# A change to a kernel

A Trainium2 kernel in raw Bass. Each change is traced through the code before it is run; then its result is given, and at the end why.

## The inputs

From the reference program:

~~~python
kernel_name = 'mk_sandwich_d1_jaxref_r8_37ff7d'
~~~

The reference program's inputs, by name, type and shape:

~~~text
L0_attn_x: float32 [2, 1024, 128]
L0_attn_in_proj_w: float32 [512, 128]
L0_attn_conv_w: float32 [256, 4]
L0_attn_conv_b: float32 [256]
L0_attn_x_proj_w: float32 [96, 256]
L0_attn_dt_proj_w: float32 [256, 64]
L0_attn_dt_proj_b: float32 [256]
L0_attn_A_log: float32 [256, 16]
L0_attn_D: float32 [256]
L0_attn_out_proj_w: float32 [128, 256]
L0_attn_c_fc_w: float32 [256, 128]
L0_attn_c_proj_w: float32 [128, 256]
L0_ffn_Ws: float32 [128, 8]
L0_ffn_bs: float32 [8]
L0_ffn_W1: float32 [8, 128, 512]
L0_ffn_b1: float32 [8, 512]
L0_ffn_W2: float32 [8, 512, 128]
L0_ffn_b2: float32 [8, 128]
~~~

## The kernel

This version passes the check below. Parts that the changes do not touch are left out, as marked.

~~~python
from contextlib import ExitStack
import concourse.bass as bass
from concourse import mybir
ALU = mybir.AluOpType
ACT = mybir.ActivationFunctionType
F32 = mybir.dt.float32
BF16 = mybir.dt.bfloat16
I32 = mybir.dt.int32
AX_X = mybir.AxisListType.X
LN_EPS = 1e-05
RMS_EPS = 2.0 ** -23
ONE_BITS = 30
def sandwich_kernel(nc, x, in_w_t, conv_w, conv_b, xp_w_t, dt_w_t, dt_b, a_log, d_skip, out_w_t,
                    fc_w_t, pr_w_t, ws, bs, w1, b1, w2, b2, out):
    B, T, DM = x.shape
    DI = conv_w.shape[0]
    NS = a_log.shape[1]
    TAPS = conv_w.shape[1]
    R = dt_w_t.shape[0]
    E, _, F = w1.shape
    P = 128
    N = B * T
    NT = N // P
    TB = T // P
    CH = 512
    HC = T // CH
    CT = CH // P
    H = DI // P
    XR = R + 2 * NS
    LO = 16
    KSEL = N // E
    SH = KSEL // P
    HI = KSEL // LO
    LOW_HI = P // LO
    FK = F // P
    FH = fc_w_t.shape[1] // P
    RING = 4
    STEP_BITS = 3
    NTHR = 2 ** STEP_BITS - 1
    ROUNDS = ONE_BITS // STEP_BITS
    CLEARED = 48
    NC = B * HC
    NLOADS = 14
    assert E * HI == P and DM == P and H == 2 and HC == 2 and TB == 8 and E * NT == P and SH == 2 and FH == 2 and 2 * NC == 8
    assert NS % RING == 0 and ROUNDS * STEP_BITS == ONE_BITS
    bc_dram = nc.dram_tensor("bc_rows", (B, 2, NS, T), F32, kind="Internal").ap()
    ROW = DM + E
    xb_dram = nc.dram_tensor("ffn_in_rows", (N, ROW), F32, kind="Internal").ap()
    fin_dram = nc.dram_tensor("ffn_sum_rows", (N, DM), F32, kind="Internal").ap()
    with ExitStack() as ctx:
        def sb(name, shape, dt=F32):
            return ctx.enter_context(nc.sbuf_tensor(name, shape, dt))
        def sem(name):
            return ctx.enter_context(nc.semaphore(name))
        win = sb("win", [P, 2 * DI])
        convw = sb("convw", [P, H, TAPS])
        xpw = sb("xpw", [P, H, XR])
# ... lines 58 to 63 left out
        b2r = sb("b2r", [P, E, DM])
# ... lines 65 to 70 left out
        ident = sb("ident", [P, P])
# ... lines 72 to 74 left out
        earlier = sb("earlier_token", [P, P], BF16)
# ... lines 76 to 88 left out
        X = sb("X", [P, NT, DM])
        XA = sb("XA", [P, NT, DM])
        LG = sb("LG", [P, E, NT])
        XC = sb("XC", [P, B, H, T])
        SZ = sb("SZ", [P, B, H, T])
        DT = sb("DT", [P, B, H, T])
        DU = sb("DU", [P, B, H, T])
        DA = sb("DA", [P, 2, H, T])
        DB = sb("DB", [P, RING, H, T])
        BC = sb("BC", [P, RING, 2, T])
        bst = sb("bst", [P, NC, CT, 6])
        mv = sb("mv", [P, NC, CT, 2])
        vv = sb("vv", [P, NC, 2, CT])
        rs = sb("rs", [P, NC, 2, CT])
        DAf = DA[:, :, :, :].rearrange("p r h t -> p (r h t)")
        DBf = DB[:, :, :, :].rearrange("p r h t -> p (r h t)")
        BCf = BC[:, :, :, :].rearrange("p r w t -> p (r w t)")
        def lent(ring, at, *dims):
            n = 1
            for d in dims:
                n *= d
            names = " ".join(f"d{i}" for i in range(len(dims)))
            kw = {f"d{i}": d for i, d in enumerate(dims)}
            v = ring[:, at:at + n]
            return v.rearrange(f"p ({names}) -> p {names}", **kw) if len(dims) > 1 else v
        NX = H * (TAPS - 1 + T)
# ... lines 115 to 118 left out
        tmp1 = [lent(DBf, (2 * b) * H * T, HC, H, CH) for b in range(B)]
        tmp2 = [lent(DBf, (2 * b + 1) * H * T, HC, H, CH) for b in range(B)]
# ... lines 121 to 133 left out
        PT = sb("PT", [P, NT, E])
# ... lines 135 to 147 left out
        BCb = BCf.bitcast(BF16)
        ohh = lent(BCb, 0, NT, E, HI)
        ohl = lent(BCb, NT * E * HI, NT, E, LO)
        ohv = lent(BCb, NT * E * (HI + LO), NT, 2, E, LO)
        reach = lent(DAf.bitcast(BF16), 0, NT, NTHR, E)
        dm = sb("dm", [P, 2, E, LO])
        dv = sb("dv", [P, 2, LO])
        tok = sb("tok", [P, LO])
        spread = sb("spread", [P, LOW_HI, LO])
        idx = sb("idx", [P, E + 2, SH], I32)
        gidx = [sb(f"gidx{i}", [P, SH], I32) for i in range(2)]
        sidx = [sb(f"sidx{i}", [P, SH], I32) for i in range(2)]
        prob = [sb(f"prob{i}", [P, SH]) for i in range(2)]
        w1s = lent(DAf, 1024, 2, F)
        w2s = lent(DAf, 2048, 2, FK, DM)
        xi = [lent(DBf, i * 288, SH, ROW) for i in range(2)]
        xiT = [lent(DBf, 7168 + i * 256, KSEL) for i in range(2)]
        hT = [lent(DBf, 1024 + i * 1024, FK, KSEL) for i in range(2)]
        ost = [lent(DBf, 3072 + i * 256, SH, DM) for i in range(2)]
        NC5 = NT // CT
        bst5 = sb("bst5", [P, NC5, CT, 6])
        mv5 = sb("mv5", [P, NC5, CT, 2])
# ... lines 170 to 174 left out
        PS = ctx.enter_context(nc.psum_tensor("PS", [P, 8, CH], F32))
# ... lines 176 to 182 left out
        s_dtp = sem("dt_product"); s_ex = sem("softplus_parts"); s_e1 = sem("softplus_head"); s_sp = sem("softplus_tail")
# ... lines 184 to 191 left out
        s_xbp = sem("ffn_in_turned"); s_xbt = sem("ffn_in_t"); s_lp = sem("logit_product"); s_lg = sem("logits")
        s_sub = sem("logits_less_max"); s_pe = sem("exp_logits"); s_pr = sem("probs")
        s_cn = sem("counts"); s_ct = sem("counts_summed"); s_rw = sem("row_sums"); s_rt = sem("rows_summed")
        s_gt = [sem(f"gathered{i}") for i in range(2)]
        s_wl = [sem(f"expert_weights{i}") for i in range(2)]
        s_xtu = sem("gathered_turned"); s_xit = sem("gathered_t"); s_hp = sem("w1_product"); s_ge = sem("gelu")
        s_o2 = sem("w2_product"); s_os = sem("expert_out"); s_sc = sem("scattered")
        s_fl = [sem(f"ffn_sum_loaded{i}") for i in range(NC5)]
        s_st5 = sem("ln4_stats"); s_r5 = sem("ln4_scales"); s_res = sem("result"); s_out = sem("stored"); s_pt = sem("probs_by_token"); s_pw = sem("probs_stored"); s_nm = sem("ln4_normed"); s_oh = sem("one_hots"); s_dp = sem("slot_tokens"); s_spd = sem("slot_tokens_spread"); s_ixp = sem("index_product"); s_nb = sem("ln4_shifts")
        s_past = sem("past_a_wait"); s_th = sem("thresholds"); s_gi = sem("gather_indices"); s_si = sem("scatter_indices"); s_v5 = sem("ln4_variances"); s_ab = sem("softplus_abs"); s_eu = sem("softplus_exp")
        convb = vcol[:, NB1:NB1 + 2]
        dtb = vcol[:, NB1 + 2:NB1 + 4]
        dcol = vcol[:, NB1 + 4:NB1 + 6]
# ... lines 205 to 208 left out
        def _(sp):
            for c in range(NC):
                ts = slice(c * CT, (c + 1) * CT)
                sp.dma_start(X[:, ts, :], x_rows[:, ts, :]).then_inc(s_x[c], 16)
                if c == 0:
                    sp.dma_start(win[:, :], in_w_t).then_inc(s_wi, 16)
            loads = [
                (vrows[0:NB1, :], b1.rearrange("e (k p) -> (e k) p", p=P)),
# ... lines 217 to 236 left out
            for b in range(B):
                with sp.Fori(0, NS // RING) as it:
                    s = it * RING
                    for i in range(RING):
                        sp.wait_ge(s_dB, s + (b * NS + i + 1))
                        sp.wait_ge(s_g, s + (b * NS + i + 1))
                        sp.dma_start(BC[:, i, :, :],
                                     bc_dram[b, :, s + i, :].unsqueeze(0).broadcast_to([P, 2, T])
                                     ).then_inc(s_bc[i], 16)
            for c in range(NC):
                sp.wait_ge(s_xb, c + 1)
                sp.dma_start(xb_dram.rearrange("(t p) d -> p t d", p=P)[:, c * CT:(c + 1) * CT, 0:DM],
                             xb[:, c, :, :]).then_inc(s_xw, 16)
            sp.wait_ge(s_pt, 1)
            sp.dma_start(xb_dram.rearrange("(t p) d -> p t d", p=P)[:, :, DM:ROW], PT[:, :, :]).then_inc(s_pw, 16)
            with sp.Fori(0, E // 2) as it:
                e = it * 2
                for u in range(2):
                    sp.wait_ge(s_o2, e + u + 1)
                    sp.dma_start(w1s[:, u, :], w1[e + u, :, :]).then_inc(s_wl[u], 16)
                    sp.dma_start(w2s[:, u, :, :], w2[e + u, :, :].rearrange("(k p) d -> p k d", p=P)
                                 ).then_inc(s_wl[u], 16)
            sp.wait_ge(s_sc, CLEARED + 32 * E)
            for c in range(NC5):
                sp.dma_start(fin[:, c, :, :], fin_dram.rearrange("(t p) d -> p t d", p=P)[:, c * CT:(c + 1) * CT, :]
                             ).then_inc(s_fl[c], 16)
            for c in range(NC5):
                sp.wait_ge(s_res, c + 1)
                sp.dma_start(out_rows[:, c * CT:(c + 1) * CT, :], res[:, c, :, :]).then_inc(s_out, 16)
            sp.wait_ge(s_out, 16 * NC5)
        @block.gpsimd
        def _(pool):
# ... lines 269 to 294 left out
            for t in range(0, NT, 6):
                n = min(6, NT - t)
                pool.dma_start(fin_dram.rearrange("(t p) d -> p t d", p=P)[:, t:t + n, :],
                               zero[:, :].unsqueeze(1).broadcast_to([P, n, DM])).then_inc(s_sc, 16)
            for c in range(NC):
                b, hc = divmod(c, HC)
                n = slice(hc * CH, (hc + 1) * CH)
                pool.wait_ge(s_e1, c + 1)
                pool.tensor_tensor(tmp1[b][:, hc, :, :], DU[:, b, :, n], tmp1[b][:, hc, :, :], ALU.subtract)
                pool.drain()
                pool.wait_ge(s_ex, c + 1)
                pool.tensor_tensor(tmp1[b][:, hc, :, :], tmp1[b][:, hc, :, :], tmp2[b][:, hc, :, :], ALU.add).then_inc(s_sp, 1)
            pool.wait_ge(s_du, HC)
            for b in range(B):
                with pool.Fori(0, NS // RING) as it:
# ... lines 310 to 328 left out
                    pool.tensor_tensor(rs2[:, c, :], vv2[:, c, :], expn[:, 0:CT], ALU.pow).then_inc(scales, 1)
            pool.wait_ge(s_pr, 1)
            pool.tensor_copy(PT[:, :, :], LG[:, :, :].rearrange("p e t -> p t e")).then_inc(s_pt, 1)
            def gather(u, n):
                pool.wait_ge(s_gi, n)
                pool.sem_inc(s_past, 1)
                for j in range(SH):
                    pool.indirect_dma_start(
                        out=xi[u][:, j, :], out_offset=None, in_=xb_dram[:, :],
                        in_offset=bass.IndirectOffsetOnAxis(ap=gidx[u][:, j:j + 1], axis=0)).then_inc(s_gt[u], 16)
            def scatter(e, u):
                pool.wait_ge(s_os, e + (u + 3))
                pool.wait_ge(s_sc, e * 32 + (u * 32 + CLEARED))
                pool.sem_inc(s_past, 1)
                for j in range(SH):
                    pool.indirect_dma_start(
                        out=fin_dram[:, :], out_offset=bass.IndirectOffsetOnAxis(ap=sidx[u][:, j:j + 1], axis=0),
                        in_=ost[u][:, j, :], in_offset=None, compute_op=ALU.add).then_inc(s_sc, 16)
            pool.wait_ge(s_xw, 16 * NC)
            pool.wait_ge(s_sc, CLEARED)
            pool.wait_ge(s_pw, 16)
            for u in range(2):
                gather(u, u + 1)
            with pool.Fori(0, E // 2 - 1) as it:
                e = it * 2
                for u in range(2):
                    gather(u, e + (u + 3))
                for u in range(2):
                    scatter(e, u)
            for u in range(2):
                scatter(E - 2, u)
            for c in range(NT // CT):
                pool.wait_ge(s_st5, c + 1)
                pool.tensor_scalar(vv5[:, c, :], mv5[:, c, :, 1], LN_EPS, None, ALU.add).then_inc(s_v5, 1)
                pool.wait_ge(s_v5, c + 1)
                pool.tensor_tensor(rs5[:, c, :], vv5[:, c, :], expn[:, 0:CT], ALU.pow).then_inc(s_r5, 1)
        @block.scalar
        def _(act):
            act.sem_inc(s_xit, 2)
            act.sem_inc(s_ge, 2)
            for c in range(NC):
                act.wait_ge(s_xtp, c + 1)
                act.copy(xnT[:, c, :], PS[:, 2 * c, :]).then_inc(s_xt, 1)
            for c in range(NC):
                b, hc = divmod(c, HC)
# ... lines 374 to 377 left out
            for c in range(NC):
                b, hc = divmod(c, HC)
                n = slice(hc * CH, (hc + 1) * CH)
                act.wait_ge(s_zp, c + 1)
                act.activation(SZ[:, b, :, n], PS[:, 2 * c:2 * c + 2, :], ACT.Silu).then_inc(s_z, 1)
            for c in range(NC):
                b, hc = divmod(c, HC)
# ... lines 385 to 389 left out
            for c in range(NC):
                act.wait_ge(s_dbp, c + 1)
                act.copy(dbl[0:XR, c, :], PS[0:XR, 2 * c, :]).then_inc(s_db, 1)
            for c in range(NC):
                b, hc = divmod(c, HC)
                n = slice(hc * CH, (hc + 1) * CH)
                act.wait_ge(s_dtp, c + 1)
                for h in range(H):
                    act.activation(tmp2[b][:, hc, h, :], PS[:, 2 * c + h, :], ACT.Abs, bias=dtb[:, h:h + 1])
                    last = act.activation(DT[:, b, h, n], PS[:, 2 * c + h, :], ACT.Relu, bias=dtb[:, h:h + 1])
                last.then_inc(s_ab, 1)
            act.activation(aexp[:, :, :], alog[:, :, :], ACT.Exp).then_inc(s_ae, 1)
            for c in range(NC):
                b, hc = divmod(c, HC)
                n = slice(hc * CH, (hc + 1) * CH)
                act.wait_ge(s_ab, c + 1)
                act.activation(DU[:, b, :, n], tmp2[b][:, hc, :, :], ACT.Exp, scale=-1.0).then_inc(s_eu, 1)
            for c in range(NC):
                b, hc = divmod(c, HC)
                n = slice(hc * CH, (hc + 1) * CH)
                act.wait_ge(s_eu, c + 1)
                act.activation(tmp2[b][:, hc, :, :], DU[:, b, :, n], ACT.Ln, bias=1.0).then_inc(s_ex, 1)
            act.wait_ge(s_an, 1)
            act.wait_ge(s_bw, 16 * NC)
            act.wait_ge(s_du, HC)
            for b in range(B):
                with act.Fori(0, NS // RING) as it:
# ... lines 417 to 429 left out
            for c in range(NC):
                act.wait_ge(s_htp, c + 1)
                act.copy(hnT[:, c, :], PS[:, 2 * c + 1, :]).then_inc(s_ht, 1)
            for c in range(NC):
                act.wait_ge(s_fp, c + 1)
                act.activation(rel[:, c, :, :], PS[:, 2 * c:2 * c + 2, :], ACT.Relu).then_inc(s_re, 1)
            for c in range(NC):
                act.wait_ge(s_xbp, c + 1)
                act.copy(xbT[:, c, :], PS[:, 2 * c + 1, :]).then_inc(s_xbt, 1)
            act.wait_ge(s_sub, 1)
            act.activation(LG[:, :, :], LG[:, :, :], ACT.Exp).then_inc(s_pe, 1)
            with act.Fori(0, E // 2) as it:
                e = it * 2
                for u in range(2):
                    act.wait_ge(s_xtu, e + (u + 1))
                    act.copy(xiT[u][:, :], PS[:, 2 + u, 0:KSEL]).then_inc(s_xit, 1)
                for u in range(2):
                    act.wait_ge(s_hp, e + (u + 1))
                    act.wait_ge(s_o2, e + (u + 1))
                    for k in range(FK):
                        last = act.activation(hT[u][:, k, :], PS[:, 4 + 2 * u + k // 2, (k % 2) * KSEL:(k % 2 + 1) * KSEL],
                                              ACT.Gelu_apprx_tanh, bias=vcol[:, bass.ds(e * FK + (u * FK + k), 1)])
                    last.then_inc(s_ge, 1)
            for c in range(NC5):
                act.wait_ge(s_nb, c + 1)
                act.wait_ge(s_r5, c + 1)
                for j in range(CT):
# ... lines 457 to 460 left out
        def _(dve):
# ... lines 462 to 477 left out
            def layer_stats(rows, c, done):
                for j in range(CT):
                    dve.bn_stats(bst[:, c, j, :], rows(j))
                dve.drain()
                for j in range(CT):
                    last = dve.bn_aggr(mv[:, c, j, :], bst[:, c, j, :])
                last.then_inc(done, 1)
# ... lines 485 to 490 left out
                    last = dve.tensor_scalar(xn[:, c, j, :], X[:, c * CT + j, :], mv[:, c, j, 0:1],
                                             rs[:, c, 1, j:j + 1], ALU.subtract, ALU.mult)
                last.then_inc(s_xn, 1)
            for t in range(NT):
                c, j = divmod(t, CT)
                dve.tensor_scalar(XA[:, t, :], X[:, t, :], mv[:, c, j, 0:1], rs[:, c, 0, j:j + 1], ALU.subtract, ALU.mult)
            dve.wait_ge(s_vt, 1)
            dve.tensor_copy(vcol[:, :], PS[:, 7, 0:NB1 + 6]).then_inc(s_vc, 1)
            dve.wait_ge(s_vc, 1)
# ... lines 500 to 514 left out
                    if k < TAPS - 1:
                        dve.drain()
                last.then_inc(s_cv, 1)
            dve.wait_ge(s_ae, 1)
            dve.tensor_scalar(aneg[:, :, :], aexp[:, :, :], -1.0, None, ALU.mult).then_inc(s_an, 1)
            for c in range(NC):
                b, hc = divmod(c, HC)
                n = slice(hc * CH, (hc + 1) * CH)
                dve.wait_ge(s_eu, c + 1)
                dve.tensor_scalar(tmp1[b][:, hc, :, :], DU[:, b, :, n], 1.0, -1.0, ALU.add, ALU.add).then_inc(s_e1, 1)
            for c in range(NC):
                b, hc = divmod(c, HC)
                n = slice(hc * CH, (hc + 1) * CH)
                dve.wait_ge(s_sp, c + 1)
                dve.tensor_tensor(tmp1[b][:, hc, :, :], tmp1[b][:, hc, :, :], DU[:, b, :, n], ALU.min)
                dve.drain()
                dve.tensor_tensor(DT[:, b, :, n], DT[:, b, :, n], tmp1[b][:, hc, :, :], ALU.add)
                dve.drain()
                dve.tensor_tensor(DU[:, b, :, n], DT[:, b, :, n], XC[:, b, :, n], ALU.mult).then_inc(s_du, 1)
            for b in range(B):
                with dve.Fori(0, NS // RING) as it:
# ... lines 536 to 629 left out
            def ranks(tile_totals, among_tile):
                dve.tensor_copy(tot[:, :, :], tile_totals)
                dve.drain()
                dve.tensor_tensor_scan(flat(run[:, :, :]), flat(fresh[:, :, :]), flat(tot[:, :, :]), 0.0, ALU.mult, ALU.add)
                dve.drain()
                dve.tensor_tensor(rank[:, :, :], run[:, :, :], tot[:, :, :], ALU.subtract)
                dve.drain()
                dve.tensor_tensor(rank[:, :, :], rank[:, :, :], among_tile, ALU.add)
                dve.drain()
# ... lines 639 to 669 left out
            dve.tensor_tensor(ohv[:, :, 1, :, :].rearrange("p t e l -> p t (e l)"),
                              ohl[:, :, :, :].rearrange("p t e l -> p t (e l)"),
                              iota_b[:, 0:NT].unsqueeze(2).broadcast_to([P, NT, E * LO]), ALU.mult).then_inc(s_oh, 1)
            dve.wait_ge(s_dp, 1)
            dve.tensor_tensor(dm[:, :, :, :].rearrange("p v e l -> p v e l"),
# ... lines 675 to 681 left out
            dve.tensor_tensor(spread[:, :, :], tok[:, :].unsqueeze(1).broadcast_to([P, LOW_HI, LO]),
                              of_slot8[:, :].unsqueeze(2).broadcast_to([P, LOW_HI, LO]), ALU.mult).then_inc(s_spd, 1)
            dve.wait_ge(s_ixp, 1)
            dve.memset(idx[:, E:E + 2, :], 0)
            dve.tensor_copy(idx[:, 0:E, :].rearrange("p e j -> p (e j)"), PS[:, 3, 0:E * SH])
            dve.drain()
            for u in range(2):
                dve.tensor_copy(gidx[u][:, :], idx[:, u, :]).then_inc(s_gi, 1)
            with dve.Fori(0, E // 2) as it:
                e = it * 2
                for u in range(2):
                    dve.wait_ge(s_xtu, e + (u + 1))
                    dve.tensor_copy(prob[u][:, :], xi[u][:, :, bass.ds(e + (DM + u), 1)].rearrange("p j o -> p (j o)"))
                    dve.drain()
                    dve.tensor_copy(gidx[u][:, :], idx[:, e + (u + 2), :]).then_inc(s_gi, 1)
                for u in range(2):
                    dve.wait_ge(s_o2, e + (u + 3))
                    dve.wait_ge(s_sc, e * 32 + (u * 32 + CLEARED - 32))
                    for j in range(SH):
                        dve.tensor_tensor(ost[u][:, j, :], PS[:, u, j * DM:(j + 1) * DM], b2r[:, e + u, :], ALU.add)
                    dve.tensor_copy(sidx[u][:, :], idx[:, e + u, :])
                    dve.drain()
                    for j in range(SH):
                        last = dve.tensor_scalar(ost[u][:, j, :], ost[u][:, j, :], prob[u][:, j:j + 1],
                                                 None, ALU.mult)
                    last.then_inc(s_os, 1)
            for c in range(NC5):
                dve.wait_ge(s_fl[c], 16)
# ... lines 710 to 715 left out
            for c in range(NC5):
                dve.wait_ge(s_r5, c + 1)
                dve.scalar_tensor_tensor(nb5[:, c, :], mv5[:, c, :, 0], -1.0, rs5[:, c, :], ALU.mult, ALU.mult).then_inc(s_nb, 1)
            for c in range(NC5):
                dve.wait_ge(s_nm, c + 1)
                dve.tensor_tensor(res[:, c, :, :], fin[:, c, :, :], XA[:, c * CT:(c + 1) * CT, :], ALU.add).then_inc(s_res, 1)
        @block.tensor
        def _(pe):
# ... lines 724 to 745 left out
                    last = pe.matmul(PS[:, 2 * c + h, :], win[:, DI + h * P:DI + (h + 1) * P], xnT[:, c, :],
                                     start=True, stop=True)
                last.then_inc(s_zp, 1)
            for c in range(NC):
                b, hc = divmod(c, HC)
                n = slice(hc * CH, (hc + 1) * CH)
                pe.wait_ge(s_xc, c + 1)
                for h in range(H):
                    last = pe.matmul(PS[0:XR, 2 * c, :], xpw[:, h, :], XC[:, b, h, n], start=(h == 0), stop=(h == H - 1))
                last.then_inc(s_dbp, 1)
            for c in range(NC):
                pe.wait_ge(s_db, c + 1)
                for h in range(H):
                    last = pe.matmul(PS[:, 2 * c + h, :], dtw[:, h * P:(h + 1) * P], dbl[0:R, c, :],
                                     start=True, stop=True)
                last.then_inc(s_dtp, 1)
            pe.wait_ge(s_dd, 1)
            for c in range(NC):
                b, hc = divmod(c, HC)
                pe.wait_ge(s_ab, c + 1)
                for h in range(H):
                    pe.matmul(PS[:, 2 * c + h, :], diagd[:, h, :], XC[:, b, h, hc * CH:(hc + 1) * CH],
                              start=True, stop=False, skip_group_check=True)
            for b in range(B):
# ... lines 770 to 826 left out
            for k in range(2):
                pe.matmul(PS[:, 6, k * P:(k + 1) * P], ones_b[:, :], flat(ge[:, k, :, :]), start=True, stop=True)
            pe.matmul(PS[:, 6, 2 * P:3 * P], earlier[:, :], flat(ge[:, 1, :, :]), start=True, stop=True).then_inc(s_rt, 1)
            pe.wait_ge(s_rw, 2)
            pe.matmul(PS[:, 5, 0:P], ones_b[:, :], flat(sel[:, :, :]), start=True, stop=True)
            pe.matmul(PS[:, 5, P:2 * P], earlier[:, :], flat(sel[:, :, :]), start=True, stop=True).then_inc(s_rt, 1)
            pe.wait_ge(s_oh, 1)
            for t in range(NT):
# ... lines 835 to 837 left out
            pe.wait_ge(s_spd, 1)
            pe.matmul(PS[:, 3, 0:E * SH], spread[:, :, :].rearrange("p a l -> p (a l)"),
                      of_half[:, :, :].rearrange("p e j -> p (e j)"), start=True, stop=True).then_inc(s_ixp, 1)
            with pe.Fori(0, E // 2) as it:
                e = it * 2
                for u in range(2):
                    pe.wait_ge(s_gt[u], e * 16 + 32)
                    pe.wait_ge(s_xit, e + (u + 1))
                    for j in range(SH):
                        last = pe.transpose(PS[:, 2 + u, j * P:(j + 1) * P], xi[u][:, j, 0:DM], ident[:, :])
                    last.then_inc(s_xtu, 1)
                for u in range(2):
                    pe.wait_ge(s_xit, e + (u + 3))
                    pe.wait_ge(s_wl[u], e * 16 + 32)
                    pe.wait_ge(s_ge, e + (u + 1))
                    for k in range(FK):
                        last = pe.matmul(PS[:, 4 + 2 * u + k // 2, (k % 2) * KSEL:(k % 2 + 1) * KSEL],
                                         w1s[:, u, k * P:(k + 1) * P], xiT[u][:, :], start=True, stop=True)
                    last.then_inc(s_hp, 1)
                for u in range(2):
                    pe.wait_ge(s_ge, e + (u + 3))
                    pe.wait_ge(s_os, e + (u + 1))
                    for j in range(SH):
                        o = PS[:, u, j * DM:(j + 1) * DM]
                        for k in range(FK):
                            last = pe.matmul(o, hT[u][:, k, j * P:(j + 1) * P], w2s[:, u, k, :],
                                             start=(k == 0), stop=(k == FK - 1))
                    last.then_inc(s_o2, 1)
_INS = ["x", "in_proj_w", "conv_w", "conv_b", "x_proj_w", "dt_proj_w", "dt_proj_b", "A_log", "D", "out_proj_w",
        "c_fc_w", "c_proj_w"]
_TURNED = {"in_proj_w", "x_proj_w", "dt_proj_w", "out_proj_w", "c_fc_w", "c_proj_w"}
_FFN = ["Ws", "bs", "W1", "b1", "W2", "b2"]
def kernel(**inputs):
# ... lines 871 to 876 left out
    for name in ["L0_attn_" + n for n in _INS] + ["L0_ffn_" + n for n in _FFN]:
# ... lines 878 to 882 left out
        args.append(nc.dram_tensor(f"in_{name}_dram", a.shape, _mybir.dt.from_np(a.dtype), kind="ExternalInput").ap())
    out = nc.dram_tensor("out_0_dram", inputs["L0_attn_x"].shape, _mybir.dt.float32, kind="ExternalOutput").ap()
# ... lines 885 to 888 left out
~~~

## The check

Each version is built for the chip and then run in the instruction-level simulator with its race detector on. The run must end, and the outputs must be finite and agree with the reference within bounds. A version can fail by a data race, a semaphore race, a deadlock, NaN or inf, wrong values, a read of memory that it has not written, or a refusal by the build. The simulator fills memory that was never written with NaN and refuses most reads of bytes that still belong to an earlier tile.

## Change 1, to the kernel above

~~~diff
--- before.py
+++ after.py
@@ -35,11 +35,13 @@
     FK = F // P
     FH = fc_w_t.shape[1] // P
     RING = 4
+    XP = 4
     STEP_BITS = 3
     NTHR = 2 ** STEP_BITS - 1
     ROUNDS = ONE_BITS // STEP_BITS
     CLEARED = 48
     NC = B * HC
+    TAILS = 3
     NLOADS = 14
     assert E * HI == P and DM == P and H == 2 and HC == 2 and TB == 8 and E * NT == P and SH == 2 and FH == 2 and 2 * NC == 8
     assert NS % RING == 0 and ROUNDS * STEP_BITS == ONE_BITS
@@ -149,21 +151,18 @@
         ohh = lent(BCb, 0, NT, E, HI)
         ohl = lent(BCb, NT * E * HI, NT, E, LO)
         ohv = lent(BCb, NT * E * (HI + LO), NT, 2, E, LO)
-        reach = lent(DAf.bitcast(BF16), 0, NT, NTHR, E)
+        reach = lent(BCb, 2 * 6144, NT, NTHR, E)
         dm = sb("dm", [P, 2, E, LO])
         dv = sb("dv", [P, 2, LO])
         tok = sb("tok", [P, LO])
         spread = sb("spread", [P, LOW_HI, LO])
-        idx = sb("idx", [P, E + 2, SH], I32)
-        gidx = [sb(f"gidx{i}", [P, SH], I32) for i in range(2)]
-        sidx = [sb(f"sidx{i}", [P, SH], I32) for i in range(2)]
-        prob = [sb(f"prob{i}", [P, SH]) for i in range(2)]
-        w1s = lent(DAf, 1024, 2, F)
-        w2s = lent(DAf, 2048, 2, FK, DM)
-        xi = [lent(DBf, i * 288, SH, ROW) for i in range(2)]
-        xiT = [lent(DBf, 7168 + i * 256, KSEL) for i in range(2)]
-        hT = [lent(DBf, 1024 + i * 1024, FK, KSEL) for i in range(2)]
-        ost = [lent(DBf, 3072 + i * 256, SH, DM) for i in range(2)]
+        idx = sb("idx", [P, E, SH], I32)
+        w1s = lent(DAf, 0, XP, F)
+        w2s = lent(DAf, XP * F, XP, FK, DM)
+        xi = [lent(DBf, i * SH * ROW, SH, ROW) for i in range(XP)]
+        hT = [lent(DBf, 2048 + i * 1024, FK, KSEL) for i in range(2)]
+        ost = [lent(DBf, 4096 + i * 256, SH, DM) for i in range(2)]
+        xiT = [lent(DBf, 4608 + i * 256, KSEL) for i in range(2)]
         NC5 = NT // CT
         bst5 = sb("bst5", [P, NC5, CT, 6])
         mv5 = sb("mv5", [P, NC5, CT, 2])
@@ -192,13 +191,13 @@
         s_xbp = sem("ffn_in_turned"); s_xbt = sem("ffn_in_t"); s_lp = sem("logit_product"); s_lg = sem("logits")
         s_sub = sem("logits_less_max"); s_pe = sem("exp_logits"); s_pr = sem("probs")
         s_cn = sem("counts"); s_ct = sem("counts_summed"); s_rw = sem("row_sums"); s_rt = sem("rows_summed")
-        s_gt = [sem(f"gathered{i}") for i in range(2)]
-        s_wl = [sem(f"expert_weights{i}") for i in range(2)]
+        s_gt = [sem(f"gathered{i}") for i in range(XP)]
+        s_wl = [sem(f"expert_weights{i}") for i in range(XP)]
         s_xtu = sem("gathered_turned"); s_xit = sem("gathered_t"); s_hp = sem("w1_product"); s_ge = sem("gelu")
         s_o2 = sem("w2_product"); s_os = sem("expert_out"); s_sc = sem("scattered")
         s_fl = [sem(f"ffn_sum_loaded{i}") for i in range(NC5)]
         s_st5 = sem("ln4_stats"); s_r5 = sem("ln4_scales"); s_res = sem("result"); s_out = sem("stored"); s_pt = sem("probs_by_token"); s_pw = sem("probs_stored"); s_nm = sem("ln4_normed"); s_oh = sem("one_hots"); s_dp = sem("slot_tokens"); s_spd = sem("slot_tokens_spread"); s_ixp = sem("index_product"); s_nb = sem("ln4_shifts")
-        s_past = sem("past_a_wait"); s_th = sem("thresholds"); s_gi = sem("gather_indices"); s_si = sem("scatter_indices"); s_v5 = sem("ln4_variances"); s_ab = sem("softplus_abs"); s_eu = sem("softplus_exp")
+        s_th = sem("thresholds"); s_idx = sem("indices"); s_v5 = sem("ln4_variances"); s_ab = sem("softplus_abs"); s_vm = sem("softplus_max"); s_eu = sem("softplus_exp")
         convb = vcol[:, NB1:NB1 + 2]
         dtb = vcol[:, NB1 + 2:NB1 + 4]
         dcol = vcol[:, NB1 + 4:NB1 + 6]
@@ -247,15 +246,17 @@
                 sp.wait_ge(s_xb, c + 1)
                 sp.dma_start(xb_dram.rearrange("(t p) d -> p t d", p=P)[:, c * CT:(c + 1) * CT, 0:DM],
                              xb[:, c, :, :]).then_inc(s_xw, 16)
+            def load_expert(e):
+                sp.dma_start(w1s[:, e % XP, :], w1[e, :, :]).then_inc(s_wl[e % XP], 16)
+                sp.dma_start(w2s[:, e % XP, :, :], w2[e, :, :].rearrange("(k p) d -> p k d", p=P)
+                             ).then_inc(s_wl[e % XP], 16)
+            for e in range(XP):
+                load_expert(e)
             sp.wait_ge(s_pt, 1)
             sp.dma_start(xb_dram.rearrange("(t p) d -> p t d", p=P)[:, :, DM:ROW], PT[:, :, :]).then_inc(s_pw, 16)
-            with sp.Fori(0, E // 2) as it:
-                e = it * 2
-                for u in range(2):
-                    sp.wait_ge(s_o2, e + u + 1)
-                    sp.dma_start(w1s[:, u, :], w1[e + u, :, :]).then_inc(s_wl[u], 16)
-                    sp.dma_start(w2s[:, u, :, :], w2[e + u, :, :].rearrange("(k p) d -> p k d", p=P)
-                                 ).then_inc(s_wl[u], 16)
+            for e in range(XP, E):
+                sp.wait_ge(s_o2, 2 + e - XP + 1)
+                load_expert(e)
             sp.wait_ge(s_sc, CLEARED + 32 * E)
             for c in range(NC5):
                 sp.dma_start(fin[:, c, :, :], fin_dram.rearrange("(t p) d -> p t d", p=P)[:, c * CT:(c + 1) * CT, :]
@@ -296,7 +297,7 @@
                 n = min(6, NT - t)
                 pool.dma_start(fin_dram.rearrange("(t p) d -> p t d", p=P)[:, t:t + n, :],
                                zero[:, :].unsqueeze(1).broadcast_to([P, n, DM])).then_inc(s_sc, 16)
-            for c in range(NC):
+            for c in range(TAILS):
                 b, hc = divmod(c, HC)
                 n = slice(hc * CH, (hc + 1) * CH)
                 pool.wait_ge(s_e1, c + 1)
@@ -329,34 +330,29 @@
                     pool.tensor_tensor(rs2[:, c, :], vv2[:, c, :], expn[:, 0:CT], ALU.pow).then_inc(scales, 1)
             pool.wait_ge(s_pr, 1)
             pool.tensor_copy(PT[:, :, :], LG[:, :, :].rearrange("p e t -> p t e")).then_inc(s_pt, 1)
-            def gather(u, n):
-                pool.wait_ge(s_gi, n)
-                pool.sem_inc(s_past, 1)
+            def gather(e):
                 for j in range(SH):
                     pool.indirect_dma_start(
-                        out=xi[u][:, j, :], out_offset=None, in_=xb_dram[:, :],
-                        in_offset=bass.IndirectOffsetOnAxis(ap=gidx[u][:, j:j + 1], axis=0)).then_inc(s_gt[u], 16)
-            def scatter(e, u):
-                pool.wait_ge(s_os, e + (u + 3))
-                pool.wait_ge(s_sc, e * 32 + (u * 32 + CLEARED))
-                pool.sem_inc(s_past, 1)
+                        out=xi[e % XP][:, j, :], out_offset=None, in_=xb_dram[:, :],
+                        in_offset=bass.IndirectOffsetOnAxis(ap=idx[:, e, j:j + 1], axis=0)).then_inc(s_gt[e % XP], 16)
+            def scatter(e):
+                pool.wait_ge(s_os, 2 + e + 1)
+                pool.wait_ge(s_sc, CLEARED + e * 32)
                 for j in range(SH):
                     pool.indirect_dma_start(
-                        out=fin_dram[:, :], out_offset=bass.IndirectOffsetOnAxis(ap=sidx[u][:, j:j + 1], axis=0),
-                        in_=ost[u][:, j, :], in_offset=None, compute_op=ALU.add).then_inc(s_sc, 16)
+                        out=fin_dram[:, :], out_offset=bass.IndirectOffsetOnAxis(ap=idx[:, e, j:j + 1], axis=0),
+                        in_=ost[e % 2][:, j, :], in_offset=None, compute_op=ALU.add).then_inc(s_sc, 16)
             pool.wait_ge(s_xw, 16 * NC)
             pool.wait_ge(s_sc, CLEARED)
             pool.wait_ge(s_pw, 16)
-            for u in range(2):
-                gather(u, u + 1)
-            with pool.Fori(0, E // 2 - 1) as it:
-                e = it * 2
-                for u in range(2):
-                    gather(u, e + (u + 3))
-                for u in range(2):
-                    scatter(e, u)
-            for u in range(2):
-                scatter(E - 2, u)
+            pool.wait_ge(s_idx, 1)
+            for e in range(XP):
+                gather(e)
+            for e in range(E):
+                scatter(e)
+                if e + XP < E:
+                    pool.wait_ge(s_gt[e % XP], 32)
+                    gather(e + XP)
             for c in range(NT // CT):
                 pool.wait_ge(s_st5, c + 1)
                 pool.tensor_scalar(vv5[:, c, :], mv5[:, c, :, 1], LN_EPS, None, ALU.add).then_inc(s_v5, 1)
@@ -390,25 +386,22 @@
             for c in range(NC):
                 act.wait_ge(s_dbp, c + 1)
                 act.copy(dbl[0:XR, c, :], PS[0:XR, 2 * c, :]).then_inc(s_db, 1)
-            for c in range(NC):
-                b, hc = divmod(c, HC)
-                n = slice(hc * CH, (hc + 1) * CH)
-                act.wait_ge(s_dtp, c + 1)
-                for h in range(H):
-                    act.activation(tmp2[b][:, hc, h, :], PS[:, 2 * c + h, :], ACT.Abs, bias=dtb[:, h:h + 1])
-                    last = act.activation(DT[:, b, h, n], PS[:, 2 * c + h, :], ACT.Relu, bias=dtb[:, h:h + 1])
-                last.then_inc(s_ab, 1)
             act.activation(aexp[:, :, :], alog[:, :, :], ACT.Exp).then_inc(s_ae, 1)
-            for c in range(NC):
-                b, hc = divmod(c, HC)
-                n = slice(hc * CH, (hc + 1) * CH)
-                act.wait_ge(s_ab, c + 1)
-                act.activation(DU[:, b, :, n], tmp2[b][:, hc, :, :], ACT.Exp, scale=-1.0).then_inc(s_eu, 1)
-            for c in range(NC):
-                b, hc = divmod(c, HC)
-                n = slice(hc * CH, (hc + 1) * CH)
-                act.wait_ge(s_eu, c + 1)
-                act.activation(tmp2[b][:, hc, :, :], DU[:, b, :, n], ACT.Ln, bias=1.0).then_inc(s_ex, 1)
+            for b in range(B):
+                for hc in range(HC):
+                    act.wait_ge(s_dtp, b * HC + hc + 1)
+                    for h in range(H):
+                        last = act.activation(tmp2[b][:, hc, h, :], PS[:, 2 * (b * HC + hc) + h, :], ACT.Abs,
+                                              bias=dtb[:, h:h + 1])
+                    last.then_inc(s_ab, 1)
+                for hc in range(HC):
+                    n = slice(hc * CH, (hc + 1) * CH)
+                    act.wait_ge(s_ab, b * HC + hc + 1)
+                    act.activation(DU[:, b, :, n], tmp2[b][:, hc, :, :], ACT.Exp, scale=-1.0).then_inc(s_eu, 1)
+                for hc in range(HC):
+                    n = slice(hc * CH, (hc + 1) * CH)
+                    act.wait_ge(s_eu, b * HC + hc + 1)
+                    act.activation(tmp2[b][:, hc, :, :], DU[:, b, :, n], ACT.Ln, bias=1.0).then_inc(s_ex, 1)
             act.wait_ge(s_an, 1)
             act.wait_ge(s_bw, 16 * NC)
             act.wait_ge(s_du, HC)
@@ -438,18 +431,27 @@
                 act.copy(xbT[:, c, :], PS[:, 2 * c + 1, :]).then_inc(s_xbt, 1)
             act.wait_ge(s_sub, 1)
             act.activation(LG[:, :, :], LG[:, :, :], ACT.Exp).then_inc(s_pe, 1)
-            with act.Fori(0, E // 2) as it:
-                e = it * 2
-                for u in range(2):
+            with act.Fori(0, E // XP) as it:
+                e = it * XP
+                def take_turned(u):
                     act.wait_ge(s_xtu, e + (u + 1))
-                    act.copy(xiT[u][:, :], PS[:, 2 + u, 0:KSEL]).then_inc(s_xit, 1)
-                for u in range(2):
+                    act.copy(xiT[u % 2][:, :], PS[:, 2 + u % 2, 0:KSEL]).then_inc(s_xit, 1)
+                def gelu(u):
                     act.wait_ge(s_hp, e + (u + 1))
                     act.wait_ge(s_o2, e + (u + 1))
                     for k in range(FK):
-                        last = act.activation(hT[u][:, k, :], PS[:, 4 + 2 * u + k // 2, (k % 2) * KSEL:(k % 2 + 1) * KSEL],
+                        last = act.activation(hT[u % 2][:, k, :],
+                                              PS[:, 4 + 2 * (u % 2) + k // 2, (k % 2) * KSEL:(k % 2 + 1) * KSEL],
                                               ACT.Gelu_apprx_tanh, bias=vcol[:, bass.ds(e * FK + (u * FK + k), 1)])
                     last.then_inc(s_ge, 1)
+                take_turned(0)
+                take_turned(1)
+                gelu(0)
+                take_turned(2)
+                gelu(1)
+                take_turned(3)
+                gelu(2)
+                gelu(3)
             for c in range(NC5):
                 act.wait_ge(s_nb, c + 1)
                 act.wait_ge(s_r5, c + 1)
@@ -491,9 +493,6 @@
                     last = dve.tensor_scalar(xn[:, c, j, :], X[:, c * CT + j, :], mv[:, c, j, 0:1],
                                              rs[:, c, 1, j:j + 1], ALU.subtract, ALU.mult)
                 last.then_inc(s_xn, 1)
-            for t in range(NT):
-                c, j = divmod(t, CT)
-                dve.tensor_scalar(XA[:, t, :], X[:, t, :], mv[:, c, j, 0:1], rs[:, c, 0, j:j + 1], ALU.subtract, ALU.mult)
             dve.wait_ge(s_vt, 1)
             dve.tensor_copy(vcol[:, :], PS[:, 7, 0:NB1 + 6]).then_inc(s_vc, 1)
             dve.wait_ge(s_vc, 1)
@@ -515,20 +514,46 @@
                     if k < TAPS - 1:
                         dve.drain()
                 last.then_inc(s_cv, 1)
+            for t in range(NT):
+                c, j = divmod(t, CT)
+                dve.tensor_scalar(XA[:, t, :], X[:, t, :], mv[:, c, j, 0:1], rs[:, c, 0, j:j + 1], ALU.subtract, ALU.mult)
+            def parts(c):
+                b, hc = divmod(c, HC)
+                n = slice(hc * CH, (hc + 1) * CH)
+                dve.wait_ge(s_ab, c + 1)
+                for h in range(H):
+                    last = dve.tensor_scalar(DT[:, b, h, n], PS[:, 2 * c + h, :], dtb[:, h:h + 1], 0.0, ALU.add, ALU.max)
+                last.then_inc(s_vm, 1)
+            def log_argument(c):
+                b, hc = divmod(c, HC)
+                dve.wait_ge(s_eu, c + 1)
+                dve.tensor_scalar(tmp1[b][:, hc, :, :], DU[:, b, :, hc * CH:(hc + 1) * CH], 1.0, -1.0,
+                                  ALU.add, ALU.add).then_inc(s_e1, 1)
+            parts(0)
+            parts(1)
+            log_argument(0)
+            parts(2)
+            log_argument(1)
+            parts(3)
             dve.wait_ge(s_ae, 1)
             dve.tensor_scalar(aneg[:, :, :], aexp[:, :, :], -1.0, None, ALU.mult).then_inc(s_an, 1)
+            log_argument(2)
+            log_argument(3)
             for c in range(NC):
                 b, hc = divmod(c, HC)
                 n = slice(hc * CH, (hc + 1) * CH)
-                dve.wait_ge(s_eu, c + 1)
-                dve.tensor_scalar(tmp1[b][:, hc, :, :], DU[:, b, :, n], 1.0, -1.0, ALU.add, ALU.add).then_inc(s_e1, 1)
-            for c in range(NC):
-                b, hc = divmod(c, HC)
-                n = slice(hc * CH, (hc + 1) * CH)
-                dve.wait_ge(s_sp, c + 1)
-                dve.tensor_tensor(tmp1[b][:, hc, :, :], tmp1[b][:, hc, :, :], DU[:, b, :, n], ALU.min)
-                dve.drain()
-                dve.tensor_tensor(DT[:, b, :, n], DT[:, b, :, n], tmp1[b][:, hc, :, :], ALU.add)
+                tail = tmp1[b][:, hc, :, :]
+                if c < TAILS:
+                    dve.wait_ge(s_sp, c + 1)
+                else:
+                    dve.tensor_tensor(tail, DU[:, b, :, n], tail, ALU.subtract)
+                    dve.wait_ge(s_ex, c + 1)
+                    dve.drain()
+                    dve.tensor_tensor(tail, tail, tmp2[b][:, hc, :, :], ALU.add)
+                    dve.drain()
+                dve.tensor_tensor(tail, tail, DU[:, b, :, n], ALU.min)
+                dve.drain()
+                dve.tensor_tensor(DT[:, b, :, n], DT[:, b, :, n], tail, ALU.add)
                 dve.drain()
                 dve.tensor_tensor(DU[:, b, :, n], DT[:, b, :, n], XC[:, b, :, n], ALU.mult).then_inc(s_du, 1)
             for b in range(B):
@@ -682,28 +707,18 @@
             dve.tensor_tensor(spread[:, :, :], tok[:, :].unsqueeze(1).broadcast_to([P, LOW_HI, LO]),
                               of_slot8[:, :].unsqueeze(2).broadcast_to([P, LOW_HI, LO]), ALU.mult).then_inc(s_spd, 1)
             dve.wait_ge(s_ixp, 1)
-            dve.memset(idx[:, E:E + 2, :], 0)
-            dve.tensor_copy(idx[:, 0:E, :].rearrange("p e j -> p (e j)"), PS[:, 3, 0:E * SH])
-            dve.drain()
-            for u in range(2):
-                dve.tensor_copy(gidx[u][:, :], idx[:, u, :]).then_inc(s_gi, 1)
-            with dve.Fori(0, E // 2) as it:
-                e = it * 2
-                for u in range(2):
-                    dve.wait_ge(s_xtu, e + (u + 1))
-                    dve.tensor_copy(prob[u][:, :], xi[u][:, :, bass.ds(e + (DM + u), 1)].rearrange("p j o -> p (j o)"))
-                    dve.drain()
-                    dve.tensor_copy(gidx[u][:, :], idx[:, e + (u + 2), :]).then_inc(s_gi, 1)
-                for u in range(2):
+            dve.tensor_copy(idx[:, :, :].rearrange("p e j -> p (e j)"), PS[:, 3, 0:E * SH]).then_inc(s_idx, 1)
+            with dve.Fori(0, E // XP) as it:
+                e = it * XP
+                for u in range(XP):
                     dve.wait_ge(s_o2, e + (u + 3))
                     dve.wait_ge(s_sc, e * 32 + (u * 32 + CLEARED - 32))
-                    for j in range(SH):
-                        dve.tensor_tensor(ost[u][:, j, :], PS[:, u, j * DM:(j + 1) * DM], b2r[:, e + u, :], ALU.add)
-                    dve.tensor_copy(sidx[u][:, :], idx[:, e + u, :])
+                    dve.tensor_tensor(ost[u % 2][:, :, :], PS[:, u % 2, 0:SH * DM].rearrange("p (j d) -> p j d", j=SH),
+                                      b2r[:, e + u, :].unsqueeze(1).broadcast_to([P, SH, DM]), ALU.add)
                     dve.drain()
                     for j in range(SH):
-                        last = dve.tensor_scalar(ost[u][:, j, :], ost[u][:, j, :], prob[u][:, j:j + 1],
-                                                 None, ALU.mult)
+                        last = dve.tensor_scalar(ost[u % 2][:, j, :], ost[u % 2][:, j, :],
+                                                 xi[u][:, j, bass.ds(e + (DM + u), 1)], None, ALU.mult)
                     last.then_inc(s_os, 1)
             for c in range(NC5):
                 dve.wait_ge(s_fl[c], 16)
@@ -746,23 +761,32 @@
                     last = pe.matmul(PS[:, 2 * c + h, :], win[:, DI + h * P:DI + (h + 1) * P], xnT[:, c, :],
                                      start=True, stop=True)
                 last.then_inc(s_zp, 1)
-            for c in range(NC):
-                b, hc = divmod(c, HC)
-                n = slice(hc * CH, (hc + 1) * CH)
+            def x_dbl(c):
+                b, hc = divmod(c, HC)
                 pe.wait_ge(s_xc, c + 1)
+                pe.wait_ge(s_z, c + 1)
                 for h in range(H):
-                    last = pe.matmul(PS[0:XR, 2 * c, :], xpw[:, h, :], XC[:, b, h, n], start=(h == 0), stop=(h == H - 1))
+                    last = pe.matmul(PS[0:XR, 2 * c, :], xpw[:, h, :], XC[:, b, h, hc * CH:(hc + 1) * CH],
+                                     start=(h == 0), stop=(h == H - 1))
                 last.then_inc(s_dbp, 1)
-            for c in range(NC):
+            def dt(c):
                 pe.wait_ge(s_db, c + 1)
                 for h in range(H):
                     last = pe.matmul(PS[:, 2 * c + h, :], dtw[:, h * P:(h + 1) * P], dbl[0:R, c, :],
                                      start=True, stop=True)
                 last.then_inc(s_dtp, 1)
+            x_dbl(0)
+            x_dbl(1)
+            dt(0)
+            x_dbl(2)
+            dt(1)
+            x_dbl(3)
+            dt(2)
+            dt(3)
             pe.wait_ge(s_dd, 1)
             for c in range(NC):
                 b, hc = divmod(c, HC)
-                pe.wait_ge(s_ab, c + 1)
+                pe.wait_ge(s_vm, c + 1)
                 for h in range(H):
                     pe.matmul(PS[:, 2 * c + h, :], diagd[:, h, :], XC[:, b, h, hc * CH:(hc + 1) * CH],
                               start=True, stop=False, skip_group_check=True)
@@ -838,31 +862,42 @@
             pe.wait_ge(s_spd, 1)
             pe.matmul(PS[:, 3, 0:E * SH], spread[:, :, :].rearrange("p a l -> p (a l)"),
                       of_half[:, :, :].rearrange("p e j -> p (e j)"), start=True, stop=True).then_inc(s_ixp, 1)
-            with pe.Fori(0, E // 2) as it:
-                e = it * 2
-                for u in range(2):
-                    pe.wait_ge(s_gt[u], e * 16 + 32)
+            with pe.Fori(0, E // XP) as it:
+                e = it * XP
+                def turn(u):
+                    pe.wait_ge(s_gt[u], e * (32 // XP) + 32)
                     pe.wait_ge(s_xit, e + (u + 1))
                     for j in range(SH):
-                        last = pe.transpose(PS[:, 2 + u, j * P:(j + 1) * P], xi[u][:, j, 0:DM], ident[:, :])
+                        last = pe.transpose(PS[:, 2 + u % 2, j * P:(j + 1) * P], xi[u][:, j, 0:DM], ident[:, :])
                     last.then_inc(s_xtu, 1)
-                for u in range(2):
+                def first_product(u):
                     pe.wait_ge(s_xit, e + (u + 3))
-                    pe.wait_ge(s_wl[u], e * 16 + 32)
+                    pe.wait_ge(s_wl[u], e * (32 // XP) + 32)
                     pe.wait_ge(s_ge, e + (u + 1))
                     for k in range(FK):
-                        last = pe.matmul(PS[:, 4 + 2 * u + k // 2, (k % 2) * KSEL:(k % 2 + 1) * KSEL],
-                                         w1s[:, u, k * P:(k + 1) * P], xiT[u][:, :], start=True, stop=True)
+                        last = pe.matmul(PS[:, 4 + 2 * (u % 2) + k // 2, (k % 2) * KSEL:(k % 2 + 1) * KSEL],
+                                         w1s[:, u, k * P:(k + 1) * P], xiT[u % 2][:, :], start=True, stop=True)
                     last.then_inc(s_hp, 1)
-                for u in range(2):
+                def second_product(u):
                     pe.wait_ge(s_ge, e + (u + 3))
                     pe.wait_ge(s_os, e + (u + 1))
                     for j in range(SH):
-                        o = PS[:, u, j * DM:(j + 1) * DM]
                         for k in range(FK):
-                            last = pe.matmul(o, hT[u][:, k, j * P:(j + 1) * P], w2s[:, u, k, :],
-                                             start=(k == 0), stop=(k == FK - 1))
+                            last = pe.matmul(PS[:, u % 2, j * DM:(j + 1) * DM], hT[u % 2][:, k, j * P:(j + 1) * P],
+                                             w2s[:, u, k, :], start=(k == 0), stop=(k == FK - 1))
                     last.then_inc(s_o2, 1)
+                turn(0)
+                turn(1)
+                first_product(0)
+                first_product(1)
+                turn(2)
+                second_product(0)
+                turn(3)
+                second_product(1)
+                first_product(2)
+                first_product(3)
+                second_product(2)
+                second_product(3)
 _INS = ["x", "in_proj_w", "conv_w", "conv_b", "x_proj_w", "dt_proj_w", "dt_proj_b", "A_log", "D", "out_proj_w",
         "c_fc_w", "c_proj_w"]
 _TURNED = {"in_proj_w", "x_proj_w", "dt_proj_w", "out_proj_w", "c_fc_w", "c_proj_w"}
~~~

### Trace

1. The diff in order.
   - `XP = 4` and `TAILS = 3` are added.
   - `reach` moves from DA to BC; `idx` shrinks to E; `gidx`, `sidx`, `prob` go; `w1s`, `w2s`, `xi` become four deep; `hT`, `ost`, `xiT` move inside DB.
   - `s_gt`, `s_wl` become four each; `s_past`, `s_gi`, `s_si` go; `s_idx`, `s_vm` come.
   - SP: weight loads are unrolled, four of them ahead of `s_pt`.
   - Pool: softplus tails for three chunks only; gathers and scatters are unrolled and read `idx`.
   - ACT: Relu leaves, softplus goes per batch, `aexp` moves up, experts go by four.
   - DVE: the XA loop moves after the convolution; `parts` and `log_argument` are added; the last tail runs here; the expert loop reads `xi` as a scalar.
   - PE: `x_dbl` and `dt` interleave, the D products wait on `s_vm`, and the expert products are reordered.

2. Sizes. SH = 2 and `E * NT == P` with KSEL = N/E = 256 give N = 2048, E = 8, NT = 16; HC = 2 gives T = 1024. The PSUM indices and the old layouts fit FK = 4, F = 512. DAf has 4096 words: `w1s` 0..2048, `w2s` 2048..4096, full but inside. DBf has 8192: `xi` 4*272 = 1088, `hT` 2048..4096, `ost` 4096..4608, `xiT` 4608..5120. These are disjoint. BCb has 16384 elements; the one-hots end at 8192 and `reach` covers 12288..13184. Other lent views (lines 115 to 147) are partly left out.

3. Do the early weight loads hit live DA data? They follow `sp.wait_ge(s_xb, c + 1)` for c = 3, after the state scan and its consumers. The one printed later user of DA, `reach`, has left it. Any hidden lent view of DA is not shown. Gathers follow `s_idx`, so the printed routing steps precede every new `xi`, `hT`, `ost` and `xiT` write.

4. PE front part. Order: x0 x1 d0 x2 d1 x3 d2 d3. `x_dbl(c)` overwrites bank 2c after `s_z` and `s_xc`. `dt(c)` writes 2c and 2c+1 after `s_db >= c+1`, when ACT has copied the bank. ACT copies four chunks in order; copy 3 needs x3, which needs d1, which needs copy 1. No cycle arises.

5. Softplus on ACT and DVE. ACT runs Abs 0, 1, Exp 0, 1, Ln 0, 1, then batch 1. `parts(c)` reads banks 2c, 2c+1 after `s_ab >= c+1`, raised after both Abs, so the two engines do not meet in a bank. PE overwrites those banks only after `s_vm`, which DVE raises after its read. DVE order p0 p1 l0 p2 l1 p3 l2 l3 needs `s_eu` at 1, 2, 3, 4, and no ACT step waits on those DVE results. DT is now written and added to on DVE, with drains between.

6. Is `alog` ordered before the earlier `aexp`? Its load and wait lines are left out. The preceding copy waits `s_dbp >= 4`, raised by x3, which follows d1 on PE; PE waits for loads made before `dt` are still covered.

7. The tails. Pool handles c = 0, 1, 2 and DVE waits `s_sp` to 3, matching three increments. For c = 3, DVE subtracts DU minus the log argument; `log_argument(3)` lies many drained instructions earlier. Then it waits `s_ex >= 4`, drains, adds `tmp2`, drains, takes the minimum. DU is overwritten last, after Ln read it. Pool used to read `tmp2[1]` itself. Could a later DB ring write now catch DVE's read? `tmp1[1]` is slot 2 and `tmp2[1]` slot 3. The ring writer's lines are partly left out. DVE already read `tmp1[1]` in chunk 3 before; the new `tmp2` read comes earlier in that chunk than the final `tmp1` read, so an order protecting slot 2 also protects slot 3 if the writer fills slots in sequence.

8. Moved XA loop. DVE reads X, `mv`, `rs` after the convolution instead of before. Printed lines do not rewrite these in between; later statistics come from DVE afterwards.

9. Gathers. Can `xi[0]` be replaced too soon? `gather(4)` follows `scatter(0)`, which waits `s_os >= 3`: the initial 2 implied by the counts plus expert 0. DVE raises it after its probability reads, themselves after `s_o2`, after PE's transposes. Expert 3 fills slot 3, expert 7 reuses it after `s_os >= 6`. `s_gt[u]` is awaited at 32, then `4 * 8 + 32 = 64`; Pool waits 32 before raising it again, so no partial sum mixes. The Trainium skill's DMA page says only the full count means landing, and two DMAs of 16 give 32.

10. Weights. `s_wl[u]` is awaited at 32 and 64. Load 4 waits `s_o2 >= 3`, expert 0's second product; load 7 waits 6, expert 3's. Each reused slot has been read.

11. Expert pipeline. PE: t0 t1 f0 f1 t2 s0 t3 s1 f2 f3 s2 s3. ACT: tt0 tt1 g0 tt2 g1 tt3 g2 g3. t2 needs `s_xit >= 3`, which tt0 supplies. g1 stands behind tt2, which needs t2, already before s0; s1 needs g1. tt3 needs t3, before s1. g2 needs f2 and `s_o2 >= 3`; g3 needs 4. Trip two: t4 needs gather 4, hence expert 0's output, independent of s2. No cycle.

12. Reuse in that pipeline. tt2 overwrites `xiT[0]` after g0 saw f0. tt4 follows g2. `hT[0]` for g2 needs s0. Banks 4 to 7 are guarded by `s_ge >= n+1`, banks 2 and 3 by `s_xit`, banks 0 and 1 by `s_os >= n+1`. `idx` is copied from bank 3 before any gather, so t1 comes later.

13. Scatter and DVE. `scatter(e)` waits 48 + 32e, serialising accumulates. DVE expert n waits 16 + 32n, meaning scatter n-2 has landed before `ost[n % 2]` is rewritten; n = 7 gives 240 = 48 + 6*32. Does the sum have a legal form? One PSUM input and one broadcast SBUF input are allowed. The scalar `xi[u][:, j, bass.ds(...)]` is `[P, 1]` fp32, columns 128 to 135 of a 136 row; a dynamic scalar column is also used by ACT's bias. A drain precedes the multiply.

14. Removed `s_past` increments had no printed waiter; `s_gi` waiters left with them. `idx` without its zero tail is indexed only 0..7. The net growth is three semaphores.

15. No printed line yields a fault. The riskiest new access is DVE reading probabilities from `xi[u]` while Pool refills that slot; `pool.wait_ge(s_os, 2 + e + 1)` closes it. The residue is hidden lent views and the ring writer. A pass is expected.

Verdict before the run: it passes the check (chance of passing: 83 in 100).

### Result

The version passed the check.

## Why change 1 passed

A near version failed with a data race:

~~~text
PsumBankConflict: PSUM bank conflict (core 0): Activation READ(PS) and the earlier DVE READ(PS) both use PSUM bank 0, partitions 0-31, and nothing orders them: the earlier instruction is DVE instruction #119 and engine Activation is only synchronized with DVE instructions through #102.
Prior Instruction I-1133 : DVE TensorScalarPtr wait:S[dt_product]>=1 out=[dt.float32@DT_set:[[4096, 128], [1, 512]]] in=[dt.float32@PS_set:[[4096, 128], [1, 512]], dt.float32@vcol_set+34:[[38, 128], [1, 1]], 0] op0=AluOpType.add reverse0=False op1=AluOpType.max reverse1=False apply_transpose=False is_tensor_scalar_addr=False is_scalar_tensor_tensor=False is_tensor_tensor_scan=False negate_second_output=False 
[cut]
~~~

From that version to this one:

~~~diff
--- before.py
+++ after.py
@@ -521,5 +521,5 @@
                 b, hc = divmod(c, HC)
                 n = slice(hc * CH, (hc + 1) * CH)
-                dve.wait_ge(s_dtp, c + 1)
+                dve.wait_ge(s_ab, c + 1)
                 for h in range(H):
                     last = dve.tensor_scalar(DT[:, b, h, n], PS[:, 2 * c + h, :], dtb[:, h:h + 1], 0.0, ALU.add, ALU.max)
@@ -787,5 +787,4 @@
             for c in range(NC):
                 b, hc = divmod(c, HC)
-                pe.wait_ge(s_ab, c + 1)
                 pe.wait_ge(s_vm, c + 1)
                 for h in range(H):
~~~

The tightest place is the new DVE read in `parts`. Both ACT's Abs and DVE's `tensor_scalar(DT[...], PS[:, 2 * c + h, :], ...)` read banks 2c and 2c+1. The rule, from the Trainium skill's PSUM page and from the message alike: two engines may not access one bank and quadrant at once, reads against reads included.

`dve.wait_ge(s_ab, c + 1)` keeps it right. ACT raises `s_ab` on the last of chunk c's H Abs instructions, so both Abs reads are over before DVE begins.

The near version had `dve.wait_ge(s_dtp, c + 1)` there. ACT's Abs waits on `s_dtp` too, so one dt product released both engines. The message shows this: the prior DVE TensorScalarPtr carries `wait:S[dt_product]>=1`, adds and takes the max into DT, and conflicts with an Activation read in bank 0. That Activation is not printed; it is likely Abs of chunk 0, h = 0.

With DVE behind `s_ab`, `s_vm >= c + 1` implies `s_ab >= c + 1`, so PE could drop its own `s_ab` wait before the D products overwrite the banks. By the same page the near version could collide on a chip, if the two reads overlap in time (not run).

The trace in hindsight. The forecast was right. Step 5 decided it: "`parts(c)` reads banks 2c, 2c+1 after `s_ab >= c+1`, raised after both Abs", the very line that differs in the near version; it also has PE overwrite only after `s_vm`. Steps 3, 6, 7 and 8 rest partly on left-out lines: hidden lent views, the `alog` load and its wait, the DB ring writer, and hidden writers of X, `mv` and `rs`. The pass settles those doubts for the simulator only. Step 15 gave the riskiest place to the `xi[u]` refill, which `s_os` does order.

To carry over. When a PSUM read moves from ScalarE to VectorE while ScalarE still reads the same bank and quadrant, check that one of the two reads is ordered after the other's completion, and not both merely after the matmul that releases both: two reads collide as well.
